# A change to a kernel

A Trainium2 kernel in Tile. Each change is traced through the code before it is run; then its result is given, and at the end why.

## The inputs

From the reference program:

~~~python
kernel_name = 'mk_flamingo_gated_d2_seqx_r4_36c070'
~~~

The reference program's inputs, by name, type and shape:

~~~text
x: float32 [8, 256, 512]
ctx_2048: float32 [8, 256, 512]
g_xattn: float32 [2]
g_ffn: float32 [2]
L0_ffn_w_gate_up: float32 [4096, 512]
L0_ffn_w_proj: float32 [512, 2048]
L1_xattn_q_w: float32 [512, 512]
L1_xattn_q_b: float32 [512]
L1_xattn_k_w: float32 [512, 512]
L1_xattn_k_b: float32 [512]
L1_xattn_v_w: float32 [512, 512]
L1_xattn_v_b: float32 [512]
L1_xattn_k_img_w: float32 [512, 512]
L1_xattn_k_img_b: float32 [512]
L1_xattn_v_img_w: float32 [512, 512]
L1_xattn_v_img_b: float32 [512]
L1_xattn_o_w: float32 [512, 512]
L1_xattn_o_b: float32 [512]
L1_xattn_norm_q_w: float32 [512]
L1_xattn_norm_k_w: float32 [512]
L1_xattn_norm_k_img_w: float32 [512]
L1_ffn_w_norm: float32 [512]
L1_ffn_w_gv: float32 [4096, 512]
L1_ffn_w_out: float32 [512, 2048]
~~~

## The kernel

This version passes the check below.

~~~python
import math
from contextlib import ExitStack
import concourse.bass as bass
import concourse.tile as tile
from concourse import mybir
from concourse.masks import make_causal_mask, make_identity
from concourse._compat import with_exitstack
F32 = mybir.dt.float32
F32R = mybir.dt.float32r
F16 = mybir.dt.float16
BF = mybir.dt.bfloat16
F8 = mybir.dt.float8e4
U8 = mybir.dt.uint8
AF = mybir.ActivationFunctionType
ALU = mybir.AluOpType
AX = mybir.AxisListType
PSUM = bass.MemoryType.PSUM
DRAM = bass.MemoryType.DRAM
P = 128
B, S, D = 8, 256, 512
NT = B * S // P
NH, HD = 16, 32
DC = D // P
HID = 4 * D
HC = HID // P
GROUP = 64
LN_EPS = 1e-5
MAGIC = 12582912.0
MIN_SCALE = 172 * 2.0**-34
QW = 1024
UP0 = 2.0**10
H0 = 2.0**-21
MP = 3
LAG = 2
SR = 8
@with_exitstack
def flamingo_kernel(
    ctx: ExitStack,
    tc: tile.TileContext,
    x: bass.AP,
    cx: bass.AP,
    cxT: bass.AP,
    g_xattn: bass.AP,
    g_ffn: bass.AP,
    guT: bass.AP,
    projT: bass.AP,
    q_wT: bass.AP,
    k_wT: bass.AP,
    v_wT: bass.AP,
    o_wT: bass.AP,
    q_b: bass.AP,
    k_b: bass.AP,
    v_b: bass.AP,
    o_b: bass.AP,
    nq_w: bass.AP,
    nk_w: bass.AP,
    n_w: bass.AP,
    gvT: bass.AP,
    outT: bass.AP,
    out: bass.AP,
):
    nc = tc.nc
    xf = x.rearrange("b s d -> (b s) d")
    of = out.rearrange("b s d -> (b s) d")
    const = ctx.enter_context(tc.tile_pool(name="const", bufs=1))
    small = ctx.enter_context(tc.tile_pool(name="small", bufs=4))
    att = ctx.enter_context(tc.tile_pool(name="att", bufs=2))
    dram = ctx.enter_context(tc.tile_pool(name="dram", bufs=1, space=DRAM))
    ps = ctx.enter_context(tc.tile_pool(name="ps", bufs=1, space=PSUM))
    part_ps = {}
    def bank(tag, shape=(P, 512), dtype=F32, name=None):
        pool, n = part_ps[tag]
        return pool.tile(list(shape), dtype, tag=tag, name=name or tag, bufs=n)
    def banks(stack, name, **tags):
        pool = stack.enter_context(
            tc.tile_pool(name=name, bufs=1, space=PSUM, reuse_waits="tile")
        )
        part_ps.clear()
        part_ps.update({tag: (pool, n) for tag, n in tags.items()})
    def pair(shape, dtype=F32, name="s"):
        return ps.tile(list(shape), dtype, tag="s", name=name, bufs=2)
    xs = {}
    stage = {}
    def reach(i, n):
        assert stage.get(i, 0) == n - 1, (i, n)
        stage[i] = n
    def want(i, n):
        assert stage.get(i, 0) == n, (i, n)
    def load_x(i, pool):
        xs[i] = pool.tile([P, D], F32, tag=f"x{i}", name=f"x{i}", bufs=1)
        nc.sync.dma_start(out=xs[i], in_=xf[i * P : (i + 1) * P, :])
    gates = const.tile([P, 4], F32, name="gates")
    nc.scalar.dma_start(out=gates[:, 0:2], in_=g_xattn.partition_broadcast(P))
    nc.scalar.dma_start(out=gates[:, 2:4], in_=g_ffn.partition_broadcast(P))
    tg = const.tile([P, 4], F32, name="tg")
    nc.scalar.activation(tg, gates, AF.Tanh)
    tg_h0 = const.tile([P, 1], F32, name="tg_h0")
    nc.vector.tensor_scalar_mul(tg_h0, tg[:, 2:3], H0)
    ident = const.tile([P, P], F32, name="ident")
    make_identity(nc, ident)
    ident_b = const.tile([P, P], BF, name="ident_b")
    make_identity(nc, ident_b)
    mask_b = const.tile([P, P], BF, name="mask_b")
    make_causal_mask(nc, mask_b, mask_val=-1e30)
    ident_2 = ident_b.unsqueeze(1).broadcast_to([P, 2, P])
    mask_2 = mask_b.unsqueeze(1).broadcast_to([P, 2, P])
    ones = const.tile([P, HD], F32, name="ones")
    nc.gpsimd.memset(ones, 1.0)
    junk = const.tile([P, D], BF, name="junk")
    mhalf = const.tile([P, 4], F32, name="mhalf")
    nc.gpsimd.memset(mhalf, -0.5)
    blk = const.tile([P, P], BF, name="blk")
    nc.vector.memset(blk, 0.0)
    nc.vector.memset(blk[0:GROUP, 0:GROUP], 1.0 / GROUP)
    nc.vector.memset(blk[GROUP:P, GROUP:P], 1.0 / GROUP)
    chosen = const.tile([P, DC], F32, name="chosen")
    nc.vector.tensor_reduce(
        chosen,
        ident.rearrange("p (r k g) -> p g r k", r=4, g=DC)[:, :, :, 0:MP],
        AX.XY,
        ALU.add,
    )
    sel = const.tile([P, DC, P], BF, name="sel")
    for g in range(DC):
        nc.vector.tensor_copy(sel[:, g, :], chosen[:, g : g + 1].broadcast_to([P, P]))
    pick = const.tile([P, DC, HD], F32, name="pick")
    nc.gpsimd.memset(pick, 0.0)
    for g in range(DC):
        nc.gpsimd.memset(pick[:, g, SR * g : SR * (g + 1)], 1.0)
    mz = []
    for k in range(2):
        mz.append(const.tile([P, 2, P], BF, name=f"mz{k}"))
        nc.gpsimd.memset(mz[k], 0.0)
    class Tensor:
        held = False
        last = None
        def kept(self, ins):
            if self.held:
                self.last = behind(ins, self.last)
            return ins
        def matmul(self, *args, **kwargs):
            return self.kept(nc.tensor.matmul(*args, **kwargs))
        def transpose(self, *args, **kwargs):
            return self.kept(nc.tensor.transpose(*args, **kwargs))
    pe = Tensor()
    exp = [None]
    def rsqrt(src, n, mult, add):
        t = small.tile([P, 4], F32, tag="rs_t", name="rs_t")
        nc.vector.tensor_scalar(t[:, :n], src, mult, add, ALU.mult, ALU.add)
        r = small.tile([P, 4], F32, tag="rs_r", name="rs_r")
        nc.gpsimd.tensor_tensor(r[:, :n], t[:, :n], mhalf[:, :n], ALU.pow)
        return r
    def moments(tiles):
        mv = small.tile([P, 2, 2], F32, tag="ln_mv", name="ln_mv")
        for i, t in enumerate(tiles):
            st = small.tile([P, 6], F32, tag="ln_st", name="ln_st")
            nc.vector.bn_stats(st, t)
            nc.vector.bn_aggr(mv[:, i, :], st)
        return mv
    def layernorm(tiles, pool, tag, square=1.0):
        n = len(tiles)
        mv = moments(tiles)
        nc.vector.tensor_scalar_mul(mv[:, :n, 0], mv[:, :n, 0], -1.0)
        r = rsqrt(mv[:, :n, 1], n, square, square * LN_EPS)
        ys = []
        for i, t in enumerate(tiles):
            y = pool.tile([P, D], F32, tag=tag, name=tag)
            nc.gpsimd.tensor_scalar(y, t, mv[:, i, 0:1], r[:, i : i + 1], ALU.add, ALU.mult)
            ys.append(y)
        return ys
    def elementwise(engine, dst, a, b, op):
        (nc.vector if engine == "V" else nc.gpsimd).tensor_tensor(dst, a, b, op)
    def behind(ins, last):
        if last is not None:
            tc.add_manual_dep(
                ins.ins,
                last.ins.name,
                mybir.DependencyInfo(mybir.DependencyClass.NoSync, mybir.DependencyReason.DATA),
                reason="behind",
            )
        return ins
    class Row:
        last = None
        def matmul(self, *args, **kwargs):
            self.last = behind(pe.matmul(*args, **kwargs), self.last)
    def diagonal(s):
        return s.rearrange("p (b k) -> p b k", b=2)[:, :, 0:P]
    HEADS = (2, 3, 0, 1)
    def turned(srcs, dst):
        t = pair((P, 2, DC, P), name="turned")
        for i, src in enumerate(srcs):
            for c in range(DC):
                pe.transpose(t[:, i, c, :], src[:, c * P : (c + 1) * P], ident)
        nc.scalar.copy(dst.rearrange("p c (i t) -> p i c t", i=2), t)
    def linear(dst, srcT, i, w):
        for c in range(DC):
            pe.matmul(
                dst,
                lhsT=srcT[:, c, i * P : (i + 1) * P],
                rhs=w(c),
                start=(c == 0),
                stop=(c == DC - 1),
            )
    class Attention:
        n = 0
        def __init__(self, b):
            self.b = b
            self.done_steps = 0
            self.mz = mz[Attention.n % 2]
            Attention.n += 1
        def counted(self, first, steps):
            def run(f, n):
                assert self.done_steps == n, ("order", n)
                f()
                self.done_steps += 1
            return [lambda f=f, n=n: run(f, n) for n, f in enumerate(steps, first)]
        def new(self, tag, shape, dtype=F32, bufs=2):
            return att.tile([P, *shape], dtype, tag=tag, name=tag, bufs=bufs)
        def scores(self, g):
            if g == 0:
                self.nm = small.tile([P, 4, 2, DC], F32, tag="nm", name="nm", bufs=2)
            qT, kT = self.qT, self.kT
            s = [pair((P, 2, 512)) for _ in range(2)]
            at = (0, P if self.causal else S)
            to = (P if self.causal else S, S)
            row = Row()
            if self.causal:
                for r in HEADS:
                    row.matmul(
                        diagonal(s[r // 2][:, r % 2, :]),
                        lhsT=ident_b,
                        rhs=mask_2,
                        start=True,
                        stop=False,
                        skip_group_check=True,
                    )
            for qb in range(2):
                for r in HEADS:
                    rows = slice(HD * r, HD * (r + 1))
                    row.matmul(
                        s[r // 2][:, r % 2, at[qb] : at[qb] + to[qb]],
                        lhsT=qT[rows, g, qb * P : (qb + 1) * P],
                        rhs=kT[rows, g, 0 : to[qb]],
                        start=not self.causal,
                        stop=True,
                        skip_group_check=self.causal,
                    )
            for j in (1, 0):
                nm = self.nm[:, 2 * j : 2 * j + 2, :, g]
                if self.causal:
                    for qb in range(2):
                        nc.vector.tensor_reduce(
                            nm[:, :, qb],
                            s[j][:, :, at[qb] : at[qb] + to[qb]],
                            AX.X,
                            ALU.max,
                            negate=True,
                        )
                else:
                    nc.vector.tensor_reduce(
                        nm, s[j].rearrange("p r (q k) -> p r q k", q=2), AX.X, ALU.max, negate=True
                    )
        def parts(self):
            part = self.mz.rearrange("p q (r k g) -> p k r q g", r=4, g=DC)
            rest = small.tile([P, 4, 2, DC], F32, tag="nmr", name="nmr", bufs=2)
            src = self.nm
            for k in range(MP):
                for q in range(2):
                    if k + 1 < MP:
                        nc.gpsimd.tensor_scalar(
                            part[:, k, :, q], src[:, :, q], 1.0, 0.0, ALU.mult, ALU.add
                        )
                        nc.gpsimd.tensor_tensor(
                            rest[:, :, q], src[:, :, q], part[:, k, :, q], ALU.subtract
                        )
                    else:
                        nc.gpsimd.tensor_scalar(
                            part[:, k, :, q], src[:, :, q], 1.0, 0.0, ALU.mult, ALU.add
                        )
                src = rest
        def shift(self):
            t = pair((P, 2, P), BF, name="nt")
            for q in range(2):
                pe.transpose(t[:, q, :], self.mz[:, q, :], ident_b)
            self.nT = self.new("nT", [S], BF)
            nc.vector.tensor_copy(self.nT, t.rearrange("p q t -> p (q t)"))
        def exps(self, g):
            qT, kT, nT = self.qT, self.kT, self.nT
            s = [pair((P, 2, 512)) for _ in range(2)]
            at = (0, S)
            q0 = (0, P if self.causal else 0)
            row = Row()
            if self.causal:
                for r in HEADS:
                    row.matmul(
                        diagonal(s[r // 2][:, r % 2, :]),
                        lhsT=mask_b,
                        rhs=ident_2,
                        start=True,
                        stop=False,
                        skip_group_check=True,
                    )
            for kb in range(2):
                w = S - q0[kb]
                for r in HEADS:
                    rows = slice(HD * r, HD * (r + 1))
                    row.matmul(
                        s[r // 2][:, r % 2, at[kb] : at[kb] + w],
                        lhsT=kT[rows, g, kb * P : (kb + 1) * P],
                        rhs=qT[rows, g, q0[kb] : S],
                        start=not self.causal,
                        stop=False,
                        skip_group_check=self.causal,
                    )
                for r in HEADS:
                    rows = slice(HD * r, HD * (r + 1))
                    row.matmul(
                        s[r // 2][:, r % 2, at[kb] : at[kb] + w],
                        lhsT=sel[rows, g, :],
                        rhs=nT[rows, q0[kb] : S],
                        start=False,
                        stop=True,
                        skip_group_check=self.causal,
                    )
            n = at[1] + S - q0[1]
            self.p = [self.new("p", [2, n], bufs=4) for _ in range(2)]
            for j in (1, 0):
                exp[0] = nc.scalar.activation(self.p[j], s[j][:, :, 0:n], AF.Exp)
            self.at, self.q0 = at, q0
        def weigh(self, g, p):
            at, q0 = self.at, self.q0
            o = bank("o", (P, 2, S))
            for k in range(2):
                for kb in range(2):
                    for r in range(4):
                        h = 4 * g + r
                        pe.matmul(
                            o[HD * r : HD * (r + 1), k, q0[kb] : S],
                            lhsT=pick[:, g, :] if k else self.v[:, kb, h * HD : (h + 1) * HD],
                            rhs=p[r // 2][:, r % 2, at[kb] : at[kb] + S - q0[kb]],
                            start=(kb == 0),
                            stop=(kb == 1),
                            skip_group_check=self.causal,
                        )
            if g == 0:
                self.oT = self.new("oT", [DC + 2, S], bufs=1)
                self.sums = self.oT[:, DC, :]
            behind = DC + (g > 0)
            nc.scalar.copy(self.oT[:, g : behind + 1 : behind - g], o)
            if g > 0:
                nc.gpsimd.tensor_tensor(self.sums, self.sums, self.oT[:, behind, :], ALU.add)
        def looks(self):
            return self.counted(
                self.nready,
                [*(lambda g=g: self.scores(g) for g in range(DC)), self.parts, self.shift],
            )
        def weighs(self):
            def exps(g):
                self.exps(g)
                ps[g] = self.p
            ps = {}
            steps = [lambda: exps(0)]
            for g in range(DC):
                if g + 1 < DC:
                    steps.append(lambda g=g: exps(g + 1))
                steps.append(lambda g=g: self.weigh(g, ps.pop(g)))
            return self.counted(self.nready + DC + 2, steps)
        def finish(self, steps):
            return self.counted(self.nready + 3 * DC + 2, steps)
    class Attention0(Attention):
        causal = True
        nready = 3
        def ready(self):
            def load():
                self.kT = self.new("kT", [DC, S])
                nc.sync.dma_start(out=self.kT, in_=cxT[self.b].rearrange("(c p) s -> p c s", p=P))
                self.v = self.new("v", [2, D])
                nc.sync.dma_start(out=self.v, in_=cx[self.b].rearrange("(k p) d -> p k d", p=P))
            def norm():
                rows = [xs[2 * self.b], xs[2 * self.b + 1]]
                self.y = layernorm(rows, att, "y", float(HD))
            def turn():
                self.qT = self.new("qT", [DC, S])
                turned(self.y, self.qT)
            return self.counted(0, [load, norm, turn])
        def done(self):
            def add():
                t = pair((P, 2, D), name="back")
                sums = bank("o", (P, 2, P), name="sums")
                for i in range(2):
                    rows = slice(i * P, (i + 1) * P)
                    for c in range(DC):
                        pe.transpose(
                            t[:, i, c * P : (c + 1) * P], self.oT[:, c, rows], ident
                        )
                    pe.transpose(sums[:, i, :], self.sums[:, rows], ident)
                inv = small.tile([P, 2, DC, 4], F32, tag="inv", name="inv", bufs=2)
                nc.vector.reciprocal(
                    inv, sums.rearrange("p i (r g e) -> p i g r e", r=4, g=DC)[:, :, :, :, 0]
                )
                for i in range(2):
                    xt = xs[2 * self.b + i]
                    w = self.oT[:, 2 * i : 2 * i + 2, :].rearrange("p c t -> p (c t)")
                    nc.vector.tensor_tensor(
                        w.rearrange("p (h c) -> p h c", h=NH),
                        t[:, i, :].rearrange("p (h c) -> p h c", h=NH),
                        inv[:, i].rearrange("p g r -> p (g r)").unsqueeze(2).broadcast_to([P, NH, HD]),
                        ALU.mult,
                    )
                    nc.vector.scalar_tensor_tensor(
                        xt, w, tg[:, 0:1], xt, ALU.mult, ALU.add
                    )
                    reach(2 * self.b + i, 1)
            return self.finish([add])
    def load_w(pool, name, wT):
        w = pool.tile([P, DC, D], F32, tag=f"w{name}", name=f"w{name}", bufs=1)
        nc.sync.dma_start(out=w, in_=wT.rearrange("(c p) o -> p c o", p=P))
        return w
    def load_row(pool, name, row):
        t = pool.tile([P, D], F32, tag=f"r{name}", name=f"r{name}", bufs=1)
        nc.scalar.dma_start(out=t, in_=row.partition_broadcast(P))
        return t
    def timeline(*jobs):
        steps = []
        for j, (a, z, job) in enumerate(jobs):
            steps += [(a + (z - a) * (n + 0.5) / len(job), j, step) for n, step in enumerate(job)]
        for _, _, step in sorted(steps, key=lambda e: e[:2]):
            step()
    kd1 = [dram.tile([P, DC * S], F32, name=f"kd1_{b}") for b in range(B)]
    vd1 = [dram.tile([P, 2 * D], F32, name=f"vd1_{b}") for b in range(B)]
    gvq = [[dram.tile([P, HID], U8, name=f"gvq{c}{k}") for k in range(2)] for c in range(DC)]
    outq = [dram.tile([P, 4 * D], U8, name=f"outq{c}") for c in range(4)]
    x0 = ctx.enter_context(tc.tile_pool(name="x0", bufs=1))
    w0ctx = ExitStack()
    w0p = w0ctx.enter_context(tc.tile_pool(name="w0", bufs=1))
    wpr = [w0p.tile([P, 2 * D], F32R, tag=f"pr{c}", name=f"pr{c}") for c in range(HC // 2)]
    wgu = [w0p.tile([P, 2 * HID], BF, tag=f"gu{c}", name=f"gu{c}") for c in range(DC)]
    f0 = w0ctx.enter_context(tc.tile_pool(name="f0", bufs=2))
    units0 = [
        (guT[c * P : (c + 1) * P, j : j + D], wgu[c][:, j : j + D])
        for k in range(HID // D)
        for c in range(DC)
        for j in (k * D, HID + k * D)
    ] + [
        (projT[c * P : (c + 1) * P, :], wpr[c // 2][:, (c % 2) * D : (c % 2 + 1) * D])
        for c in range(HC)
    ]
    def quantize0(u, work):
        src, dst = units0[u]
        w = work.tile([P, D], F32, tag="w", name="w", bufs=2)
        a, sign, s, m = (
            work.tile([P, D], BF, tag=tag, name=tag, bufs=2) for tag in ("a", "sg", "s", "m")
        )
        nc.sync.dma_start(out=w, in_=src)
        nc.scalar.activation(a, w, AF.Abs)
        nc.scalar.activation(sign, w, AF.Sign)
        mean = bank("mean")
        pe.matmul(mean, lhsT=blk, rhs=a, start=True, stop=True)
        nc.scalar.copy(s, mean)
        nc.vector.tensor_scalar_max(s, s, MIN_SCALE)
        nc.vector.tensor_tensor(s, s, a, ALU.subtract)
        nc.vector.tensor_tensor(m, s, a, ALU.is_lt)
        elementwise("VVP"[u % 3], s, a, s, ALU.add)
        elementwise("PVV"[u % 3], m, m, sign, ALU.mult)
        nc.vector.tensor_tensor(dst, s, m, ALU.mult)
    def normed(src, w, bias, nw, dst, pool, tag, out2):
        st = {}
        def first(i):
            if i == 0:
                st["ss"] = small.tile([P, 2], F32, tag="ss", name="ss")
                st["t"] = []
                st["out"] = out2()
            t = pool.tile([P, D], F32, tag=tag, name="lin", bufs=2)
            out = st["out"](i)
            linear(out, src(), i, w)
            nc.vector.tensor_tensor(t, out, bias(), ALU.add)
            nc.scalar.activation(junk, t, AF.Square, accum_out=st["ss"][:, i : i + 1])
            st["t"].append(t)
        def scale():
            r = rsqrt(st["ss"], 2, 1.0 / D, 1e-6)
            for i, t in enumerate(st["t"]):
                if nw is None:
                    nc.gpsimd.tensor_scalar(t, t, r[:, i : i + 1], 0.0, ALU.mult, ALU.add)
                else:
                    nc.vector.scalar_tensor_tensor(t, t, r[:, i : i + 1], nw(), ALU.mult, ALU.mult)
        def turn():
            turned(st["t"], dst())
        return [lambda: first(0), lambda: first(1), scale, turn]
    def lin_banks():
        t = [bank("lin"), None]
        def get(i):
            if t[i] is None:
                t[i] = bank("lin")
            return t[i]
        return get
    def lin_out():
        if "py" in part_ps:
            return lambda i: bank(("py", "o")[i], name="lin")
        t = pair((P, 2, D), name="lin2")
        return lambda i: t[:, i, :]
    def keys_values(b, prep):
        st = {}
        def load():
            st["cT"] = prep.tile([P, DC, S], F32, tag="cT", name="cT", bufs=2)
            nc.sync.dma_start(out=st["cT"], in_=cxT[b].rearrange("(c p) s -> p c s", p=P))
        def new_keys():
            st["k"] = prep.tile([P, DC, S], F32, tag="k1", name="k1", bufs=1)
            return st["k"]
        def store():
            nc.sync.dma_start(out=kd1[b], in_=st["k"].rearrange("p c t -> p (c t)"))
        def values(kb):
            if kb == 0:
                st["v"] = prep.tile([P, 2, D], F32, tag="v1", name="v1", bufs=1)
            pl = bank("lin")
            linear(pl, st["cT"], kb, lambda c: wv[:, c, :])
            nc.vector.tensor_tensor(st["v"][:, kb, :], pl, rvb, ALU.add)
            if kb == 1:
                nc.sync.dma_start(out=vd1[b], in_=st["v"].rearrange("p k d -> p (k d)"))
        keys = normed(
            lambda: st["cT"], lambda c: wk[:, c, :], lambda: rkb, None, new_keys, prep, "lin", lin_banks
        )
        return [load, *keys, store, lambda: values(0), lambda: values(1)]
    att0 = [Attention0(b) for b in range(B)]
    with ExitStack() as part:
        banks(part, "ps0", o=1, mean=1, lin=2)
        prep = part.enter_context(tc.tile_pool(name="prep", bufs=1, side="right"))
        load_x(0, x0)
        load_x(1, x0)
        wk = load_w(prep, "k", k_wT)
        wv = load_w(prep, "v", v_wT)
        rkb, rvb = load_row(prep, "kb", k_b), load_row(prep, "vb", v_b)
        load_x(2, x0)
        load_x(3, x0)
        a, z = att0[0], att0[1]
        timeline(
            (0.0, 0.9, [lambda u=u: quantize0(u, prep) for u in range(len(units0))]),
            (0.0, 0.9, [step for b in range(B) for step in keys_values(b, prep)]),
            (0.02, 0.1, a.ready()),
            (0.12, 0.3, a.looks()),
            (0.3, 0.6, a.weighs()),
            (0.6, 0.65, a.done()),
            (0.4, 0.5, z.ready()),
            (0.62, 0.8, z.looks()),
            (0.85, 1.0, z.weighs()),
        )
    class Feed0:
        def __init__(self, b):
            self.b = b
            self.hs = {}
            self.acc = [None, None]
        def ready(self):
            def norm():
                rows = [xs[2 * self.b], xs[2 * self.b + 1]]
                want(2 * self.b, 1)
                want(2 * self.b + 1, 1)
                self.y = layernorm(rows, att, "y", UP0**-2)
            def turn():
                self.xT = f0.tile([P, 2, 2 * DC, P], F16, tag="xT", name="xT", bufs=2)
                for i, y in enumerate(self.y):
                    pp = f0.tile([P, 2, D], F16, tag="yp", name="yp", bufs=1)
                    nc.scalar.copy(pp[:, 0], y)
                    nc.vector.tensor_tensor(pp[:, 1], y, pp[:, 0], ALU.subtract)
                    nc.sync.dma_start(
                        out=self.xT[:, i], in_=pp.rearrange("p h d -> p (h d)"), transpose=True
                    )
            return [norm, turn]
        def hidden(self, i, c):
            if c == 0:
                self.acc[i] = f0.tile([P, 2, P], F32, tag="acc", name="acc", bufs=2)
            gu = bank("gu", (P, 2, 2, P))
            for k in range(2):
                for half in range(2):
                    j = k * HID + (2 * c + half) * P
                    for dc in range(DC):
                        for part in range(2):
                            pe.matmul(
                                gu[:, k, half, :],
                                lhsT=wgu[dc][:, j : j + P],
                                rhs=self.xT[:, i, part * DC + dc, :],
                                start=(dc == 0 and part == 0),
                                stop=(dc == DC - 1 and part == 1),
                            )
            h = f0.tile([P, 2, P], F32, tag="h", name="h", bufs=3)
            nc.scalar.activation(h, gu[:, 0], AF.Tanh, scale=0.5 / UP0)
            nc.vector.scalar_tensor_tensor(h, h, 1.0, gu[:, 0], ALU.add, ALU.mult)
            nc.vector.tensor_tensor(h, h, gu[:, 1], ALU.mult)
            hs = f0.tile([P, 2, 2, P], F32R, tag="hs", name="hs", bufs=4)
            nc.scalar.copy(hs[:, 0], h)
            elementwise("VP"[c % 2], hs[:, 1], h, hs[:, 0].bitcast(F32), ALU.subtract)
            sq = self.acc[i] if c == 0 else h
            nc.scalar.activation(sq, h, AF.Square, scale=H0)
            if c > 0:
                nc.gpsimd.tensor_tensor(self.acc[i], self.acc[i], sq, ALU.add)
            return hs
        def project(self, c, hs):
            if c == 0:
                self.ys = bank("y")
            for half in range(2):
                for part in range(2):
                    pe.matmul(
                        self.ys,
                        lhsT=hs[:, part, half, :],
                        rhs=wpr[c][:, half * D : (half + 1) * D],
                        start=(c == 0 and half == 0 and part == 0),
                        stop=(c == HC // 2 - 1 and half == 1 and part == 1),
                    )
        def step(self, n):
            if n < HC:
                self.hs[n] = self.hidden(n // 8, n % 8)
            n -= LAG
            if n >= 0:
                self.project(n % 8, self.hs.pop(n))
                if n % 8 == 7:
                    self.add(n // 8)
        def add(self, i):
            ssq = bank("gu", (P, 1), name="ssq")
            for half in range(2):
                pe.matmul(
                    ssq,
                    lhsT=self.acc[i][:, half, :],
                    rhs=ones[:, 0:1],
                    start=(half == 0),
                    stop=(half == 1),
                )
            r = rsqrt(ssq, 1, 1.0 / HID, 2.0**-23)
            rg = small.tile([P, 1], F32, tag="rgf", name="rgf")
            nc.vector.tensor_tensor(rg, r[:, 0:1], tg_h0, ALU.mult)
            xt = xs[2 * self.b + i]
            nc.vector.scalar_tensor_tensor(xt, self.ys, rg, xt, ALU.mult, ALU.add)
            reach(2 * self.b + i, 2)
        def chunks(self):
            return [lambda n=n: self.step(n) for n in range(HC + LAG)]
    units1 = [
        (gvT[c * P : (c + 1) * P, j : j + QW], gvq[c][j // HID][:, j % HID : j % HID + QW], 0)
        for c in range(DC)
        for j in range(0, 2 * HID, QW)
    ] + [
        (
            outT[2 * c * P : 2 * (c + 1) * P, :].rearrange("(a p) d -> p a d", p=P),
            outq[c // 2][:, (c % 2) * QW : (c % 2 + 1) * QW],
            1,
        )
        for c in range(HC // 2)
    ]
    n1 = len(units1)
    l1sum = const.tile([P, n1], F32, name="l1sum")
    winv = const.tile([P, 2], F32, name="winv")
    wscale = const.tile([P, 2], F32, name="wscale")
    def load1(u):
        src = units1[u][0]
        w = q1.tile([P, QW], F32, tag="w1", name="w1", bufs=2)
        wv = w if len(src.shape) == 2 else w.rearrange("p (a d) -> p a d", d=D)
        nc.sync.dma_start(out=wv, in_=src)
        return w
    seen = [0, 0]
    def measure1(u):
        seen[0] += 1
        w = load1(u)
        a = q1.tile([P, QW], BF, tag="q", name="a1", bufs=1)
        nc.scalar.activation(a, w, AF.Abs, accum_out=l1sum[:, u : u + 1])
    def scales1():
        n = 2 * HID * DC // QW
        assert seen == [n1, 0]
        sums = small.tile([P, 2], F32, tag="wsum", name="wsum")
        nc.vector.tensor_reduce(sums[:, 0:1], l1sum[:, 0:n], AX.X, ALU.add)
        nc.vector.tensor_reduce(sums[:, 1:2], l1sum[:, n:], AX.X, ALU.add)
        total = bank("gu", (P, 2), name="total")
        square = q1.tile([P, P], F32, tag="q8", name="square", bufs=2)
        nc.gpsimd.memset(square, 1.0)
        pe.matmul(total, lhsT=square, rhs=sums, start=True, stop=True)
        for k, m in enumerate((2 * HID * D, HID * D)):
            nc.vector.tensor_scalar(
                winv[:, k : k + 1], total[:, k : k + 1], 1.0 / m, 1e-5, ALU.mult, ALU.max
            )
        nc.vector.reciprocal(wscale, winv)
    def quantize1(u):
        seen[1] += 1
        assert seen[0] == n1
        w = load1(u)
        _, dst, k = units1[u]
        nc.gpsimd.tensor_scalar(w, w, wscale[:, k : k + 1], MAGIC, ALU.mult, ALU.add)
        q = q1.tile([P, QW], BF, tag="q", name="q1", bufs=1)
        nc.gpsimd.tensor_scalar(q, w, 1.0, -MAGIC, ALU.mult, ALU.add)
        q8 = q1.tile([P, QW], F8, tag="q8", name="q8", bufs=2)
        nc.vector.tensor_scalar(q8, q, 1.0, -1.0, ALU.min, ALU.max, saturate=False)
        nc.sync.dma_start(out=dst, in_=q8.bitcast(U8))
    class Attention1(Attention):
        causal = False
        nready = 7
        def ready(self):
            def norm():
                rows = [xs[2 * self.b], xs[2 * self.b + 1]]
                want(2 * self.b, 2)
                want(2 * self.b + 1, 2)
                self.y = layernorm(rows, att, "y")
            def turn():
                self.xT = x2.tile([P, DC, S], F32, tag="xT1", name="xT1", bufs=1)
                turned(self.y, self.xT)
            def load():
                self.kT = self.new("kT", [DC, S])
                nc.sync.dma_start(out=self.kT.rearrange("p c t -> p (c t)"), in_=kd1[self.b])
                self.v = self.new("v", [2, D])
                nc.sync.dma_start(out=self.v.rearrange("p k d -> p (k d)"), in_=vd1[self.b])
            def new_queries():
                self.qT = self.new("qT", [DC, S])
                return self.qT
            queries = normed(
                lambda: self.xT, lambda c: wq[:, c, :], lambda: rqb, lambda: rnq,
                new_queries, att, "y", lin_out,
            )
            return self.counted(0, [norm, turn, load, *queries])
        def done(self):
            def invert():
                nc.vector.reciprocal(self.oT[:, DC + 1, :], self.sums)
            def divide():
                for k in range(2):
                    w = bank(("o", "py")[k if self.b else 0], (P, 2, S), name="inv")
                    for j in range(2):
                        pe.matmul(
                            w[:, j, :],
                            lhsT=spread[:, 2 * k + j, :],
                            rhs=self.oT[:, DC + 1, :],
                            start=True,
                            stop=True,
                        )
                    cols = self.oT[:, 2 * k : 2 * k + 2, :]
                    nc.vector.tensor_tensor(cols, cols, w, ALU.mult)
            def add(i):
                xt = xs[2 * self.b + i]
                nc.gpsimd.tensor_tensor(xt, xt, rob, ALU.add)
                t = bank(("o", "py")[i if self.b else 0], name="proj")
                linear(t, self.oT, i, lambda c: wo[:, c, :])
                nc.vector.scalar_tensor_tensor(xt, t, tg[:, 1:2], xt, ALU.mult, ALU.add)
                reach(2 * self.b + i, 3)
            return self.finish([invert, divide, lambda: add(0), lambda: add(1)])
    att1 = [Attention1(b) for b in range(B)]
    x2 = ctx.enter_context(tc.tile_pool(name="x2", bufs=1, side="right", reuse_waits="tile"))
    wq = load_w(x2, "q", q_wT)
    rqb = load_row(x2, "qb", q_b)
    rnq = load_row(x2, "nq", nq_w)
    rnk = load_row(x2, "nk", nk_w)
    nc.vector.scalar_tensor_tensor(rnq, rnq, HD**-0.5, rnk, ALU.mult, ALU.mult)
    with ExitStack() as part:
        banks(part, "ps1", o=1, gu=2, y=1)
        q1 = part.enter_context(tc.tile_pool(name="q1", bufs=1, side="right", reuse_waits="tile"))
        feed0 = [Feed0(b) for b in range(B)]
        def rows(b):
            load_x(2 * b, x2)
            load_x(2 * b + 1, x2)
        jobs = [
            (-0.5, -0.4, feed0[0].ready()),
            (0.5, 3.0, [lambda u=u: measure1(u) for u in range(n1)]),
            (3.05, 3.05, [scales1]),
            (3.1, 6.5, [lambda u=u: quantize1(u) for u in range(n1)]),
            (-0.3, -0.2, att0[1].done()),
        ]
        for b in range(B):
            jobs.append((b, b + 1 + LAG / HC, feed0[b].chunks()))
            if b + 1 < B:
                jobs.append((b + 0.6, b + 0.9, feed0[b + 1].ready()))
            if b >= 2:
                jobs += [
                    (b - 2.6, b - 2.6, [lambda b=b: rows(b)]),
                    (b - 2.2, b - 1.8, att0[b].ready()),
                    (b - 1.75, b - 1.2, att0[b].looks()),
                    (b - 1.15, b - 0.6, att0[b].weighs()),
                    (b - 0.55, b - 0.55, att0[b].done()),
                ]
        jobs += [
            (6.1, 6.5, att1[0].ready()),
            (6.5, 6.95, att1[0].looks()),
            (7.0, 7.6, att1[0].weighs()),
            (7.05, 7.45, att1[1].ready()),
            (7.5, 7.95, att1[1].looks()),
        ]
        timeline(*jobs)
    w0ctx.close()
    banks(ctx, "ps2", o=1, gu=2, py=1)
    w1p = ctx.enter_context(tc.tile_pool(name="w1", bufs=1, reuse_waits="tile"))
    wo = load_w(w1p, "o", o_wT)
    rob = load_row(w1p, "ob", o_b)
    nc.vector.tensor_scalar_mul(rob, rob, tg[:, 1:2])
    nw = load_row(w1p, "nw", n_w)
    wgv = [[w1p.tile([P, HID], F8, tag=f"gv{c}{k}", name=f"gv{c}{k}") for k in range(2)] for c in range(DC)]
    wout = [w1p.tile([P, 4, D], F8, tag=f"ou{c}", name=f"ou{c}") for c in range(4)]
    for c in range(DC):
        for k in range(2):
            nc.scalar.dma_start(out=wgv[c][k].bitcast(U8), in_=gvq[c][k])
    for c in range(4):
        nc.scalar.dma_start(out=wout[c].rearrange("p a d -> p (a d)").bitcast(U8), in_=outq[c])
    work = ctx.enter_context(tc.tile_pool(name="f1", bufs=2, reuse_waits="tile"))
    spread = w1p.tile([P, DC, P], F32, name="spread")
    for g in range(DC):
        nc.vector.tensor_copy(
            spread[:, g, :].rearrange("p (r c) -> p r c", r=4),
            ident.rearrange("p (r c) -> p r c", r=4)[:, :, SR * g : SR * g + 1].broadcast_to([P, 4, HD]),
        )
    whalf = w1p.tile([P, 1], F32, name="whalf")
    nc.vector.tensor_scalar_mul(whalf, winv[:, 0:1], 0.5)
    magic = w1p.tile([P, 1], F32, name="magic")
    nc.gpsimd.memset(magic, MAGIC)
    def scale8(amax):
        inv = small.tile([P, 1], F32, tag="s8i", name="s8i")
        nc.vector.tensor_scalar(inv, amax, 1e-5, 1.0 / 127.0, ALU.max, ALU.mult)
        sc = small.tile([P, 1], F32, tag="s8", name="s8")
        nc.vector.reciprocal(sc, inv)
        return sc, inv
    class Feed1:
        def __init__(self, i):
            self.i = i
        def ready(self):
            def norm():
                xt = xs[self.i]
                want(self.i, 3)
                mv = moments([xt])
                m, var = mv[:, 0, 0:1], mv[:, 0, 1:2]
                r = rsqrt(var, 1, 1.0, LN_EPS)[:, 0:1]
                nc.vector.tensor_scalar_mul(m, m, -1.0)
                y = work.tile([P, D], F32, tag="yr", name="yr", bufs=2)
                nc.gpsimd.tensor_scalar(y, xt, m, r, ALU.add, ALU.mult)
                v2 = small.tile([P, 1], F32, tag="v2", name="v2")
                nc.vector.scalar_tensor_tensor(v2, r, r, var, ALU.mult, ALU.mult)
                r2 = rsqrt(v2, 1, 1.0, 1e-5)[:, 0:1]
                z = work.tile([P, D], F32, tag="z", name="z", bufs=2)
                nc.gpsimd.tensor_tensor(z, y, nw, ALU.mult)
                amax = small.tile([P, 1], F32, tag="amax", name="amax")
                nc.vector.tensor_reduce(amax, z, AX.X, ALU.max, apply_absolute_value=True)
                nc.vector.tensor_tensor(amax, amax, r2, ALU.mult)
                sc, inv = scale8(amax)
                nc.vector.tensor_tensor(sc, sc, r2, ALU.mult)
                self.zq = work.tile([P, D], BF, tag="zq", name="zq", bufs=2)
                nc.vector.tensor_scalar(z, z, sc, MAGIC, ALU.mult, ALU.add)
                nc.vector.tensor_scalar_add(self.zq, z, -MAGIC)
                nc.gpsimd.tensor_scalar(y, y, tg[:, 3:4], 0.0, ALU.mult, ALU.add)
                nc.gpsimd.tensor_tensor(xt, xt, y, ALU.add)
                self.back = small.tile([P, 3], F32, tag="back", name="back")
                back = self.back
                nc.gpsimd.tensor_tensor(back[:, 0:1], inv, winv[:, 0:1], ALU.mult)
                nc.gpsimd.tensor_tensor(back[:, 1:2], inv, whalf, ALU.mult)
                nc.gpsimd.tensor_tensor(back[:, 2:3], back[:, 0:1], back[:, 1:2], ALU.mult)
            def turn():
                self.zT = work.tile([P, DC, P], BF, tag="zT", name="zT", bufs=3)
                nc.sync.dma_start(out=self.zT, in_=self.zq, transpose=True)
            return [norm, turn]
        def glu(self, k):
            if k == 0:
                self.u = work.tile([P, HID], F32, tag="u", name="u", bufs=2)
                self.amax = small.tile([P, HID // S // 2], F32, tag="umax", name="umax")
            if k % 2 == 0:
                self.gv = work.tile([P, 2, 2, S], F32, tag="gv", name="gv", bufs=2)
            gu = bank("gu", (P, 2, S))
            for half in range(2):
                for c in range(DC):
                    pe.matmul(
                        gu[:, half, :],
                        lhsT=self.zT[:, c, :],
                        rhs=wgv[c][1 - half][:, k * S : (k + 1) * S],
                        start=(c == 0),
                        stop=(c == DC - 1),
                    )
            nc.scalar.copy(self.gv[:, :, k % 2, :], gu)
            if k % 2:
                g, v = (self.gv[:, half].rearrange("p k s -> p (k s)") for half in range(2))
                t = work.tile([P, 2 * S], F32, tag="t1", name="t1", bufs=2)
                nc.scalar.activation(t, g, AF.Tanh, scale=self.back[:, 1:2])
                nc.vector.scalar_tensor_tensor(t, t, 1.0, g, ALU.add, ALU.mult)
                cols = self.u[:, (k - 1) * S : (k + 1) * S]
                nc.vector.tensor_tensor(cols, t, v, ALU.mult)
                nc.vector.tensor_reduce(
                    self.amax[:, k // 2 : k // 2 + 1], cols, AX.X, ALU.max, apply_absolute_value=True
                )
        def glus(self):
            return [lambda k=k: self.glu(k) for k in range(HID // S)]
        def scale(self):
            amax = small.tile([P, 1], F32, tag="amax", name="amax")
            nc.vector.tensor_reduce(amax, self.amax, AX.X, ALU.max)
            nc.vector.tensor_tensor(amax, amax, self.back[:, 2:3], ALU.mult)
            sc, self.inv = scale8(amax)
            nc.vector.tensor_tensor(sc, sc, self.back[:, 2:3], ALU.mult)
            self.uq = work.tile([P, HID], BF, tag="uq", name="uq", bufs=1)
            return sc
        def product(self, py, c):
            pe.matmul(
                py,
                lhsT=self.uT[:, c, :],
                rhs=wout[c // 4][:, c % 4, :],
                start=(c == 0),
                stop=(c == HC - 1),
            )
        def store(self, py):
            g = small.tile([P, 1], F32, tag="g3", name="g3")
            nc.vector.tensor_scalar(g, self.inv, winv[:, 1:2], tg[:, 3:4], ALU.mult, ALU.mult)
            xt, i = xs[self.i], self.i
            nc.vector.scalar_tensor_tensor(xt, py, g, xt, ALU.mult, ALU.add)
            nc.sync.dma_start(out=of[i * P : (i + 1) * P, :], in_=xt)
        def done(self):
            def quantize():
                sc = self.scale()
                for k in range(2):
                    cols = slice(k * 1024, (k + 1) * 1024)
                    u = self.u[:, cols]
                    behind(nc.scalar.activation(u, u, AF.Identity, bias=magic, scale=sc), exp[0])
                    nc.gpsimd.tensor_scalar(self.uq[:, cols], u, 1.0, -MAGIC, ALU.mult, ALU.add)
            def turn(k):
                if k == 0:
                    self.uT = work.tile([P, HC, P], BF, tag="uT", name="uT", bufs=2)
                nc.sync.dma_start(
                    out=self.uT[:, 8 * k : 8 * (k + 1), :],
                    in_=self.uq[:, 8 * k * P : 8 * (k + 1) * P],
                    transpose=True,
                )
            def project():
                py = bank(("o", "py")[self.i % 2], name="py")
                for c in range(HC):
                    self.product(py, c)
                self.store(py)
            return [quantize, lambda: turn(0), lambda: turn(1), project]
        def last(self):
            sc = self.scale()
            self.uT = work.tile([P, HC, P], BF, tag="uT", name="uT", bufs=2)
            py = bank(("o", "py")[self.i % 2], name="py")
            for k in range(4):
                cols = slice(k * 4 * P, (k + 1) * 4 * P)
                u = self.u[:, cols]
                nc.scalar.activation(u, u, AF.Identity, bias=magic, scale=sc)
                nc.vector.tensor_scalar_add(self.uq[:, cols], u, -MAGIC)
                t = pair((P, 4, P), BF, name="ut")
                for c in range(4):
                    pe.transpose(t[:, c, :], self.uq[:, (4 * k + c) * P : (4 * k + c + 1) * P], ident_b)
                nc.vector.tensor_copy(self.uT[:, 4 * k : 4 * (k + 1), :], t)
                if k:
                    for c in range(4 * k - 4, 4 * k):
                        self.product(py, c)
            for c in range(HC - 4, HC):
                self.product(py, c)
            self.store(py)
    feed1 = [Feed1(i) for i in range(NT)]
    jobs = []
    def at(b, *steps):
        for n, step in steps:
            jobs.append((b + n / 16, b + n / 16, [step]))
    for b in range(B):
        first, second, a = feed1[2 * b], feed1[2 * b + 1], att1[b]
        at(b, *((k, step) for k, step in enumerate(first.glus() + second.glus())))
        end = b == B - 1
        for n, m, f in ((8.6, 12.2, first), (17.4, 19.2, second)):
            quantize, turn0, turn1, project = f.done()
            if end:
                m = 15.9
            if end and f is second:
                at(b, (16.0, f.last))
            else:
                at(b, (n, quantize), (n + 1, turn0), (n + 1.2, turn1), (m, project))
        if b >= 2:
            norm, turn, load, lin0, lin1, scale, turn_q = a.ready()
            at(b - 3, (8.0, norm), (11.2, turn), (12.5, load), (13.2, lin0), (14.2, lin1))
            s0, s1, s2, s3, parts, shift = a.looks()
            at(b - 3, (15.1, scale), (17.3, turn_q))
            at(b - 2, (4.5, s0), (5.6, s1), (7.6, s2), (8.7, s3), (9.9, parts))
            at(b - 1, (0.1, shift))
        if b >= 1:
            start = -0.1 if b == 1 else 0.2
            at(b - 1, *zip((start, 1.2, 2.2, 4.2, 5.2, 6.2, 6.6, 7.2), a.weighs()))
        at(b - 1, *zip((8.0, 8.4, 9.2, 10.2), a.done()))
        for n, f in ((9.9, first), (13.5, second)):
            norm, turn = f.ready()
            at(b - 1, (n, norm), (n + 1.7, turn))
    pe.held = True
    timeline(*jobs)
_PLAIN = {
    "x": "x",
    "cx": "ctx_2048",
    "g_xattn": "g_xattn",
    "g_ffn": "g_ffn",
    "q_b": "L1_xattn_q_b",
    "k_b": "L1_xattn_k_img_b",
    "v_b": "L1_xattn_v_img_b",
    "o_b": "L1_xattn_o_b",
    "nq_w": "L1_xattn_norm_q_w",
    "nk_w": "L1_xattn_norm_k_img_w",
    "n_w": "L1_ffn_w_norm",
}
_TURNED = {
    "cxT": "ctx_2048",
    "guT": "L0_ffn_w_gate_up",
    "projT": "L0_ffn_w_proj",
    "q_wT": "L1_xattn_q_w",
    "k_wT": "L1_xattn_k_img_w",
    "v_wT": "L1_xattn_v_img_w",
    "o_wT": "L1_xattn_o_w",
    "gvT": "L1_ffn_w_gv",
    "outT": "L1_ffn_w_out",
}
def kernel(**inputs):
    import numpy as _np
    import concourse.bacc as _bacc
    import concourse.tile as _tile
    from concourse import mybir as _mybir
    from concourse.bass_utils import run_bass_kernel_spmd as _run
    nc = _bacc.Bacc("TRN2", target_bir_lowering=False, num_devices=1)
    arrays, args = {}, {}
    for name, of in (_PLAIN | _TURNED).items():
        a = _np.asarray(inputs[of])
        if name in _TURNED:
            a = _np.swapaxes(a, -1, -2)
        a = _np.ascontiguousarray(a)
        arrays[f"in_{name}_dram"] = a
        args[name] = nc.dram_tensor(
            f"in_{name}_dram", a.shape, _mybir.dt.from_np(a.dtype), kind="ExternalInput"
        ).ap()
    args["out"] = nc.dram_tensor("out_0_dram", (B, S, D), F32, kind="ExternalOutput").ap()
    with _tile.TileContext(nc, schedule_with_timeline_sim=True) as tc:
        flamingo_kernel(tc, **args)
    r = _run(nc, [arrays], core_ids=[0])
    return r.results[0]["out_0_dram"]
~~~

## The check

Each version is built for the chip and then run in the instruction-level simulator with its race detector on. The run must end, and the outputs must be finite and agree with the reference within bounds. A version can fail by a data race, a semaphore race, a deadlock, NaN or inf, wrong values, a read of memory that it has not written, or a refusal by the build. The simulator fills memory that was never written with NaN and refuses most reads of bytes that still belong to an earlier tile. Tile gives a tile its slot at its first write; tiles of one tag take their slots in the order in which the code first writes them, while other ready work may be reordered; a deadlock over slots is found when the kernel is built. The race detector takes semaphore waits and drains, with what follows from them, as order. Queue order serves between TensorE's matmuls and transposes, except in the row-tile case below; on another engine it does not order a compute instruction's write after an earlier compute instruction's read, whatever the distance. It also counts as data races, when nothing orders them, two engines on one PSUM bank and 32-partition quadrant, reads included; two matmuls from different row tiles of one tiling mode into one bank and quadrant; and two Pool instructions in which different Q7 cores both read or both write the same 16 partitions, the cores being counted from each operand's start partition. A wait on an engine's compute instruction covers its earlier compute instructions. Most reads of SBUF or PSUM bytes last written under another tensor's name are refused, padding included.

## Change 1, to the kernel above

~~~diff
--- before.py
+++ after.py
@@ -495,7 +495,7 @@
         return get
     def lin_out():
         if "py" in part_ps:
-            return lambda i: bank(("py", "o")[i], name="lin")
+            return lambda i: bank("py", name="lin")
         t = pair((P, 2, D), name="lin2")
         return lambda i: t[:, i, :]
     def keys_values(b, prep):
@@ -714,7 +714,7 @@
                 nc.vector.reciprocal(self.oT[:, DC + 1, :], self.sums)
             def divide():
                 for k in range(2):
-                    w = bank(("o", "py")[k if self.b else 0], (P, 2, S), name="inv")
+                    w = bank(("o", "py")[k], (P, 2, S), name="inv")
                     for j in range(2):
                         pe.matmul(
                             w[:, j, :],
@@ -728,7 +728,7 @@
             def add(i):
                 xt = xs[2 * self.b + i]
                 nc.gpsimd.tensor_tensor(xt, xt, rob, ALU.add)
-                t = bank(("o", "py")[i if self.b else 0], name="proj")
+                t = bank(("o", "py")[i], name="proj")
                 linear(t, self.oT, i, lambda c: wo[:, c, :])
                 nc.vector.scalar_tensor_tensor(xt, t, tg[:, 1:2], xt, ALU.mult, ALU.add)
                 reach(2 * self.b + i, 3)
@@ -909,12 +909,14 @@
                     in_=self.uq[:, 8 * k * P : 8 * (k + 1) * P],
                     transpose=True,
                 )
-            def project():
-                py = bank(("o", "py")[self.i % 2], name="py")
-                for c in range(HC):
-                    self.product(py, c)
-                self.store(py)
-            return [quantize, lambda: turn(0), lambda: turn(1), project]
+            def project(k):
+                if k == 0:
+                    self.py = bank(("o", "py")[self.i % 2], name="py")
+                for c in range(8 * k, 8 * (k + 1)):
+                    self.product(self.py, c)
+                if k:
+                    self.store(self.py)
+            return [quantize, *(lambda f=f, k=k: f(k) for f in (turn, project) for k in range(2))]
         def last(self):
             sc = self.scale()
             self.uT = work.tile([P, HC, P], BF, tag="uT", name="uT", bufs=2)
@@ -941,28 +943,24 @@
             jobs.append((b + n / 16, b + n / 16, [step]))
     for b in range(B):
         first, second, a = feed1[2 * b], feed1[2 * b + 1], att1[b]
+        end = b == B - 1
         at(b, *((k, step) for k, step in enumerate(first.glus() + second.glus())))
-        end = b == B - 1
-        for n, m, f in ((8.6, 12.2, first), (17.4, 19.2, second)):
-            quantize, turn0, turn1, project = f.done()
-            if end:
-                m = 15.9
-            if end and f is second:
-                at(b, (16.0, f.last))
-            else:
-                at(b, (n, quantize), (n + 1, turn0), (n + 1.2, turn1), (m, project))
+        at(b, *zip((8.6, 9.6, 9.8, *((15.9, 15.9) if end else (13.2, 18.2))), first.done()))
+        if end:
+            at(b, (16.0, second.last))
+        else:
+            far = {B - 2: (24.2, 24.3), B - 3: (21.2, 22.2)}.get(b, (21.2, 24.2))
+            at(b, *zip((17.4, 18.4, 18.6, *far), second.done()))
         if b >= 2:
-            norm, turn, load, lin0, lin1, scale, turn_q = a.ready()
-            at(b - 3, (8.0, norm), (11.2, turn), (12.5, load), (13.2, lin0), (14.2, lin1))
-            s0, s1, s2, s3, parts, shift = a.looks()
-            at(b - 3, (15.1, scale), (17.3, turn_q))
-            at(b - 2, (4.5, s0), (5.6, s1), (7.6, s2), (8.7, s3), (9.9, parts))
-            at(b - 1, (0.1, shift))
+            late = 15.6 if b == 2 else 16.2
+            at(b - 3, *zip((3.6, 12.2, 12.5, 14.2, late, 16.5, 18.9), a.ready()))
+            at(b - 2, *zip((4.4, 6.4, 7.4, 8.4, 9.6, 15.1), a.looks()))
         if b >= 1:
-            start = -0.1 if b == 1 else 0.2
-            at(b - 1, *zip((start, 1.2, 2.2, 4.2, 5.2, 6.2, 6.6, 7.2), a.weighs()))
-        at(b - 1, *zip((8.0, 8.4, 9.2, 10.2), a.done()))
-        for n, f in ((9.9, first), (13.5, second)):
+            steps = (-0.8, 0.6, 2.3, 2.5, 3.2, 3.4, 4.2, 5.0) if end else (-0.8, 1.2, 3.2, 3.4, 4.2, 5.6, 6.2, 7.2)
+            at(b - 1, *zip(steps, a.weighs()))
+        steps = (5.1, 6.9, 7.6, 8.2) if end else (7.9, 9.2, 10.2, 11.2)
+        at(b - 1, *zip(steps, a.done()))
+        for n, f in zip((7.7, 8.4) if end else (10.3, 13.0), (first, second)):
             norm, turn = f.ready()
             at(b - 1, (n, norm), (n + 1.7, turn))
     pe.held = True
~~~

### Trace

1. The diff, hunk by hunk.
 - `lin_out`: both query tiles now use PSUM tag "py"; before they used "py" and "o".
 - `divide` and `add`: `att1[0]` now alternates "o"/"py" like the others.
 - `project` is split into `project(0)` (c 0..7) and `project(1)` (c 8..15, then `store`). The PSUM tile is kept in `self.py`.
 - Job times are new for projects, `ready`, `looks`, `weighs`, `done` and the Feed1 `ready`.

2. Step lists. `done()` gives quantize, turn(0), turn(1), project(0), project(1), with `f=f, k=k` bound. The zips carry 5 times each. `a.ready()` has 3 + 4 = 7 steps for 7 times; `looks` has 4 + 2 = 6 for 6; `weighs` has 8 for 8; Attention1's `done` has 4 for 4. No zip drops a step.

3. Does any `counted`, `want` or `reach` assert fire? Times are in sixteenths.
 - For b ≥ 2, `ready` ends at base b-3, 18.9, which is base b-2, 2.9. `looks` runs there from 4.4 to 15.1. `exps(0)` is at -0.8 of base b-1, i.e. 15.2.
 - Weighs end at 7.2 and `invert` is 7.9; at the end block they are 5.0 and 5.1.
 - `add(0)`, `add(1)` at 10.2, 11.2 precede the norms at 10.3, 13.0. At the end block 7.6 < 7.7 and 8.2 < 8.4.
 - For b=0, base -1, the same offsets hold. Every assert is met.

4. `pe.held = True` chains all TensorE work in code order. A PSUM tile held between two project halves would therefore deadlock if another tile of its tag were first written between them. Is "o" asked for inside the hold of `first`?
 - The hold is 13.2 to 18.2 from base b. Base b's own "o" users are weighs up to 7.2, divide 9.2 and add(0) 10.2, all before.
 - The next base's `weigh(0)` is at 3.2, i.e. 19.2. For the end block it is 2.3, i.e. 18.3, just after 18.2.
 - `lin_out` would have requested "o" at lin1, 16.2, but it now names only "py". At b=7 the halves are 15.9 and 15.9, sorted by j. The hold is clean.

5. Is "py" asked for inside the hold of `second`?
 - For b=0..4 the hold is 21.2 to 24.2, so 5.2 to 8.2 of the next base. Divide is at 9.2 and add(1) at 11.2; lin0 is at 14.2 and lin1 at 0.2 of a following base (or -0.4 for b=2).
 - For b=5 it is 5.2 to 6.2 of base 6. The end divide there is at 6.9 and add(1) at 8.2, so both come after.
 - For b=6 it is 8.2 to 8.3 of base 7, with nothing between. `last` takes "py" at 16.0 of base 7. No request lies inside.

6. Can another matmul destroy the half-finished sum? `start=(c == 0)` clears only the bank of the output, and the Trainium skill's PSUM page confines that clear to one bank and its quadrants. Steps 4 and 5 show no other tile in the bank. c runs 0..15 once, with stop at 15, so the sum is complete when `store` reads it.

7. `self.inv` (tag "s8i", 4 slots) now lives until `store`. Allocations from base b are: first quantize 8.6, norms 10.3 and 13.0, second quantize 17.4, next first quantize 24.6. The first's store is at 18.2, before the fifth. The second's is stored at 24.2, at 22.2 for b=5, or at 24.3 for b=6, long before its slot recurs. At the end block the norms at 7.7 and 8.4 only move earlier. This tag closes.

8. `uT` (2 slots): first 9.6 to 18.2, second 18.4 to 24.2 (22.2 for b=5, 24.3 for b=6), next first 25.6. `uq` (1 slot): 8.6 to 9.8, then 17.4 to 18.6, then 24.6. `u` (2): first written at 1, 9, 17, 25; last reads 8.6 and 17.4, before the 17 and 25 writes. None waits on a later reader.

9. `zT` (3 slots): turns at 12.0 and 14.7, next 28.0 and 30.7; the 30.7 write needs the tile whose glus end at 23. End block: turns 9.4 and 10.1 of base 6 while second(6) is being read. first(6) was finished at 7, so exactly three tiles are live. `zq` (2): 7.7 and 8.4 take both slots, and the earlier pair was turned in base 5. `back` (4): the fifth write, at 42.3, follows the quantize at 24.6.

10. Attention tags, with `ready` now earlier.
 - "y" (2): layernorm at 3.6 is read by turn 12.2; lin tiles at 14.2 and 16.2 are read by turn_q 18.9; the next layernorm is 19.6. That is tight, but after.
 - `xT1` (1): 12.2 to 16.2, next 28.2.
 - `kT`, `v` (2): loads at 12.5, 28.5, 44.5; users of the first end at 37.6 and 39.2, before 44.5. att1[3]'s load at base 0, 12.5, follows att1[1]'s last weigh at 7.2.
 - `qT` (2): written 18.9; the b-2 tile's last exps is at 5.6.
 - `nT` and `mz`: the b-2 users are finished.
 - `p` (4): exps(2) follows weigh(0) and exps(3) follows weigh(1) in both time lists.
 - `oT` (1): weigh(0) to add(1) at 11.2; next at 19.2 or 18.3. Each closes by order.

11. `att1[0]` now writes "py" as the first such tile in ps2, over bytes of ps1. Could the held chain wait on itself? The ps1 readers, down to the feed0 `add`, are traced before `pe.held` and depend on nothing later. Tile adds the wait on their release, so neither a cycle nor an unordered access results.

12. "s" pairs (2 slots): turned, scores, shift, exps and `last` each write and evacuate within one step; in ps2 `lin_out` takes the "py" branch, so no pair spans steps there. "gu" tiles are copied out in their own step.

13. Operands and spaces: `project` uses the same matmul, `store` the same VectorE read of one PSUM tensor. Tags and buffer counts are unchanged, with 4 banks for "s" and 4 for o, gu, py. `behind(..., exp[0])` points only to an exp already traced. Arithmetic per output is the same.

14. Weighing: the riskiest new access is the "o" accumulator held across 13.2 to 18.2, where the end block's `weigh(0)` comes at 18.3. It is closed by `(13.2, 18.2)` against 2.3 in the end list, and by `lin_out` no longer using "o". Data waits point backward and every checked slot wait reaches a reader traced earlier, so the forecast is a pass.

Verdict before the run: it passes the check (chance of passing: 90 in 100).

### Result

The version passed the check. It also gave the right result on a Trainium2 chip.

## Why change 1 passed

A near version deadlocked:

~~~text
DeadlockException: Deadlock detected!
Tile o_15249 (needed by I-15250, InstMatmult from kernel.py::142) is waiting for a slot of tag 'o' (without tag= or offset=, a tile's tag is its name) of pool 'ps2' (bufs=1); all of that tag's slots are held by py_15122.
If the tiles on a line above must be live at the same time, raise bufs= for their tag or give some of them another tag.
  line 1010, in kernel: with _tile.TileContext(nc, schedule_with_timeline_sim=True) as tc:
~~~

From that version to this one:

~~~diff
--- before.py
+++ after.py
@@ -950,5 +950,5 @@
             at(b, (16.0, second.last))
         else:
-            far = (24.2, 24.3) if b == B - 2 else (21.2, 24.2)
+            far = {B - 2: (24.2, 24.3), B - 3: (21.2, 22.2)}.get(b, (21.2, 24.2))
             at(b, *zip((17.4, 18.4, 18.6, *far), second.done()))
         if b >= 2:
@@ -957,9 +957,9 @@
             at(b - 2, *zip((4.4, 6.4, 7.4, 8.4, 9.6, 15.1), a.looks()))
         if b >= 1:
-            steps = (-0.8, 0.6, 1.4, 1.6, 2.6, 2.8, 3.6, 4.6) if end else (-0.8, 1.2, 3.2, 3.4, 4.2, 5.6, 6.2, 7.2)
+            steps = (-0.8, 0.6, 2.3, 2.5, 3.2, 3.4, 4.2, 5.0) if end else (-0.8, 1.2, 3.2, 3.4, 4.2, 5.6, 6.2, 7.2)
             at(b - 1, *zip(steps, a.weighs()))
-        steps = (4.9, 6.4, 7.2, 8.2) if end else (7.9, 9.2, 10.2, 11.2)
+        steps = (5.1, 6.9, 7.6, 8.2) if end else (7.9, 9.2, 10.2, 11.2)
         at(b - 1, *zip(steps, a.done()))
-        for n, f in zip((7.3, 8.4) if end else (10.3, 13.0), (first, second)):
+        for n, f in zip((7.7, 8.4) if end else (10.3, 13.0), (first, second)):
             norm, turn = f.ready()
             at(b - 1, (n, norm), (n + 1.7, turn))
~~~

`project(0)` now opens an accumulator that is released only after `store` in `project(1)`. With `pe.held = True`, TensorE instructions stay in code order. Tags "o" and "py" have one slot each in ps2. A request for the same tag between the halves therefore waits on a matmul queued behind itself. That rule follows from the code and the message.

The tightest place is base 5's `first`. Its "o" hold, 13.2 to 18.2, ends at 2.2 in base 6. The last block's `weigh(0)`, third in `steps`, is at 2.3.

In the near version it was at 1.4, inside the hold. The message fits: a Matmult needs `o_15249` while `py_15122` holds tag 'o'. The message gives no block, so this pairing is likely rather than named.

The near version had a second overlap, not reported: base 5's `second` held "py" over 5.2 to 8.2 of base 6, with `divide` at 6.4. Now `B - 3: (21.2, 22.2)` ends it at 6.2 and `divide` is at 6.9.

`lin_out` returning `bank("py", name="lin")` also matters: for b=3 to 7 lin1 comes at 16.2, inside a `first` hold, and under the old line it would have asked for "o" (that combination was not run). For b=2 it comes at 15.6 of base -1, before any `first` hold.

The trace in hindsight. Step 4 decides the case: it names the held TensorE order, the "o" hold of 13.2 to 18.2 and `weigh(0)` at 18.3. The recount agrees, since 16 + 2.3 is 18.3 and the near version's 1.4 gives 17.4, inside the hold. Step 5's hold of 5.2 to 6.2 against `divide` at 6.9 also recounts correctly. Step 11 partly rested on the builder's release waits between pools, which the printed lines do not show. The result settles that doubt for the build and the simulator, and the chip run gave the right result too.

To carry over. When an accumulation is split into two scheduled steps on a one-slot PSUM tag and the TensorE order is pinned, list every request for that tag between the halves, converting times across blocks, with special attention to blocks that have their own schedule.
